# Extra GpSimd and Vector instructions on scratch tensors in the prologue, with two new semaphores

A Trainium2 kernel in raw Bass, reviewed for correctness before it was run.

## The reference

~~~python
import numpy as np
import jax
import jax.numpy as jnp
def _softmax(x, axis=-1):
    return jax.nn.softmax(x, axis=axis)
def _gelu(x):
    return jax.nn.gelu(x, approximate=True)
def _silu(x):
    return jax.nn.silu(x)
def _sigmoid(x):
    return jax.nn.sigmoid(x)
def _layernorm(x, axis=-1, eps=1e-05):
    m = jnp.mean(x, axis=axis, keepdims=True)
    v = jnp.var(x, axis=axis, keepdims=True)
    return (x - m) / jnp.sqrt(v + eps)
def _scatter_add(tgt, idx, src, axis=0):
    return tgt.at[idx].add(src)
def _segment_sum(src, seg, n):
    return jax.ops.segment_sum(src, seg, n)
kernel_name = 'mk_dlrm_tower_d1_rec_r8_172a84'
def setup_inputs(seed: int=0):
    np.random.seed(seed)
    _w = jnp.asarray
    def _rec_inputs():
        import jax
        import jax.numpy as jnp
        _tk = jax.random.key(seed)
        dense_ctx = jax.random.normal(jax.random.fold_in(_tk, 190), (512, 16), jnp.float32)
        ids = jnp.stack([jax.random.randint(jax.random.fold_in(_tk, 200 + f), (512,), 0, v, jnp.int32) for f, v in enumerate([12500, 1000, 1250, 1000, 125000, 12500, 1250, 1000, 1000, 12500, 12500, 125000, 12500, 1000, 12500, 1250, 125000, 1000, 1000, 1250, 125000, 12500, 125000, 1250, 12500, 12500, 125000, 125000, 125000, 1250, 12500, 1250, 1000, 1250, 1250, 12500, 12500, 12500, 1250])], axis=1)
        tbl_0 = 0.05 * jax.random.normal(jax.random.fold_in(_tk, 500 + 0), (12500, 16), jnp.float32)
        tbl_1 = 0.05 * jax.random.normal(jax.random.fold_in(_tk, 500 + 1), (1000, 16), jnp.float32)
        tbl_2 = 0.05 * jax.random.normal(jax.random.fold_in(_tk, 500 + 2), (1250, 16), jnp.float32)
        tbl_3 = 0.05 * jax.random.normal(jax.random.fold_in(_tk, 500 + 3), (1000, 16), jnp.float32)
        tbl_4 = 0.05 * jax.random.normal(jax.random.fold_in(_tk, 500 + 4), (125000, 16), jnp.float32)
        tbl_5 = 0.05 * jax.random.normal(jax.random.fold_in(_tk, 500 + 5), (12500, 16), jnp.float32)
        tbl_6 = 0.05 * jax.random.normal(jax.random.fold_in(_tk, 500 + 6), (1250, 16), jnp.float32)
        tbl_7 = 0.05 * jax.random.normal(jax.random.fold_in(_tk, 500 + 7), (1000, 16), jnp.float32)
        tbl_8 = 0.05 * jax.random.normal(jax.random.fold_in(_tk, 500 + 8), (1000, 16), jnp.float32)
        tbl_9 = 0.05 * jax.random.normal(jax.random.fold_in(_tk, 500 + 9), (12500, 16), jnp.float32)
        tbl_10 = 0.05 * jax.random.normal(jax.random.fold_in(_tk, 500 + 10), (12500, 16), jnp.float32)
        tbl_11 = 0.05 * jax.random.normal(jax.random.fold_in(_tk, 500 + 11), (125000, 16), jnp.float32)
        tbl_12 = 0.05 * jax.random.normal(jax.random.fold_in(_tk, 500 + 12), (12500, 16), jnp.float32)
        tbl_13 = 0.05 * jax.random.normal(jax.random.fold_in(_tk, 500 + 13), (1000, 16), jnp.float32)
        tbl_14 = 0.05 * jax.random.normal(jax.random.fold_in(_tk, 500 + 14), (12500, 16), jnp.float32)
        tbl_15 = 0.05 * jax.random.normal(jax.random.fold_in(_tk, 500 + 15), (1250, 16), jnp.float32)
        tbl_16 = 0.05 * jax.random.normal(jax.random.fold_in(_tk, 500 + 16), (125000, 16), jnp.float32)
        tbl_17 = 0.05 * jax.random.normal(jax.random.fold_in(_tk, 500 + 17), (1000, 16), jnp.float32)
        tbl_18 = 0.05 * jax.random.normal(jax.random.fold_in(_tk, 500 + 18), (1000, 16), jnp.float32)
        tbl_19 = 0.05 * jax.random.normal(jax.random.fold_in(_tk, 500 + 19), (1250, 16), jnp.float32)
        tbl_20 = 0.05 * jax.random.normal(jax.random.fold_in(_tk, 500 + 20), (125000, 16), jnp.float32)
        tbl_21 = 0.05 * jax.random.normal(jax.random.fold_in(_tk, 500 + 21), (12500, 16), jnp.float32)
        tbl_22 = 0.05 * jax.random.normal(jax.random.fold_in(_tk, 500 + 22), (125000, 16), jnp.float32)
        tbl_23 = 0.05 * jax.random.normal(jax.random.fold_in(_tk, 500 + 23), (1250, 16), jnp.float32)
        tbl_24 = 0.05 * jax.random.normal(jax.random.fold_in(_tk, 500 + 24), (12500, 16), jnp.float32)
        tbl_25 = 0.05 * jax.random.normal(jax.random.fold_in(_tk, 500 + 25), (12500, 16), jnp.float32)
        tbl_26 = 0.05 * jax.random.normal(jax.random.fold_in(_tk, 500 + 26), (125000, 16), jnp.float32)
        tbl_27 = 0.05 * jax.random.normal(jax.random.fold_in(_tk, 500 + 27), (125000, 16), jnp.float32)
        tbl_28 = 0.05 * jax.random.normal(jax.random.fold_in(_tk, 500 + 28), (125000, 16), jnp.float32)
        tbl_29 = 0.05 * jax.random.normal(jax.random.fold_in(_tk, 500 + 29), (1250, 16), jnp.float32)
        tbl_30 = 0.05 * jax.random.normal(jax.random.fold_in(_tk, 500 + 30), (12500, 16), jnp.float32)
        tbl_31 = 0.05 * jax.random.normal(jax.random.fold_in(_tk, 500 + 31), (1250, 16), jnp.float32)
        tbl_32 = 0.05 * jax.random.normal(jax.random.fold_in(_tk, 500 + 32), (1000, 16), jnp.float32)
        tbl_33 = 0.05 * jax.random.normal(jax.random.fold_in(_tk, 500 + 33), (1250, 16), jnp.float32)
        tbl_34 = 0.05 * jax.random.normal(jax.random.fold_in(_tk, 500 + 34), (1250, 16), jnp.float32)
        tbl_35 = 0.05 * jax.random.normal(jax.random.fold_in(_tk, 500 + 35), (12500, 16), jnp.float32)
        tbl_36 = 0.05 * jax.random.normal(jax.random.fold_in(_tk, 500 + 36), (12500, 16), jnp.float32)
        tbl_37 = 0.05 * jax.random.normal(jax.random.fold_in(_tk, 500 + 37), (12500, 16), jnp.float32)
        tbl_38 = 0.05 * jax.random.normal(jax.random.fold_in(_tk, 500 + 38), (1250, 16), jnp.float32)
        _rk = jax.random.fold_in(_tk, 7)
        W_top1 = 0.0606339 * jax.random.normal(jax.random.fold_in(_tk, 801), (272, 512), jnp.float32)
        W_top2 = 0.0441942 * jax.random.normal(jax.random.fold_in(_tk, 802), (512, 256), jnp.float32)
        W_top3 = 0.0625 * jax.random.normal(jax.random.fold_in(_tk, 803), (256, 1), jnp.float32)
        b_top1 = jnp.zeros((512,), jnp.float32)
        b_top2 = jnp.zeros((256,), jnp.float32)
        return (dense_ctx, ids, tbl_0, tbl_1, tbl_2, tbl_3, tbl_4, tbl_5, tbl_6, tbl_7, tbl_8, tbl_9, tbl_10, tbl_11, tbl_12, tbl_13, tbl_14, tbl_15, tbl_16, tbl_17, tbl_18, tbl_19, tbl_20, tbl_21, tbl_22, tbl_23, tbl_24, tbl_25, tbl_26, tbl_27, tbl_28, tbl_29, tbl_30, tbl_31, tbl_32, tbl_33, tbl_34, tbl_35, tbl_36, tbl_37, tbl_38, W_top1, b_top1, W_top2, b_top2, W_top3)
    dense_ctx, ids, tbl_0, tbl_1, tbl_2, tbl_3, tbl_4, tbl_5, tbl_6, tbl_7, tbl_8, tbl_9, tbl_10, tbl_11, tbl_12, tbl_13, tbl_14, tbl_15, tbl_16, tbl_17, tbl_18, tbl_19, tbl_20, tbl_21, tbl_22, tbl_23, tbl_24, tbl_25, tbl_26, tbl_27, tbl_28, tbl_29, tbl_30, tbl_31, tbl_32, tbl_33, tbl_34, tbl_35, tbl_36, tbl_37, tbl_38, W_top1, b_top1, W_top2, b_top2, W_top3 = _rec_inputs()
    def _L0_rec_setup():
        import jax, jax.numpy as jnp
        import numpy as np
        B, M, D = (1024, 39, 16)
        S1, S2 = (128, 128)
        def _cin_layer(x0, xk, W, b):
            out = jnp.einsum('bhd,bmd,shm->bsd', xk, x0, W) + b[None, :, None]
            return jax.nn.relu(out)
        key = jax.random.key(seed)
        k0, k1, k2 = jax.random.split(key, 3)
        x0 = jax.random.normal(k0, (B, M, D), dtype=jnp.float32)
        W1 = jax.random.normal(k1, (S1, M, M), dtype=jnp.float32) * 0.05
        b1 = jnp.zeros((S1,), dtype=jnp.float32)
        W2 = jax.random.normal(k2, (S2, S1, M), dtype=jnp.float32) * 0.05
        b2 = jnp.zeros((S2,), dtype=jnp.float32)
        return {'x0': x0, 'W1': W1, 'b1': b1, 'W2': W2, 'b2': b2}
    _L0_rec_all = _L0_rec_setup()
    _L0_rec_in = {k: v for k, v in _L0_rec_all.items() if k in ('W1', 'b1', 'W2', 'b2')}
    del _L0_rec_all
    return {'dense_ctx': dense_ctx, 'ids': ids, 'tbl_0': tbl_0, 'tbl_1': tbl_1, 'tbl_2': tbl_2, 'tbl_3': tbl_3, 'tbl_4': tbl_4, 'tbl_5': tbl_5, 'tbl_6': tbl_6, 'tbl_7': tbl_7, 'tbl_8': tbl_8, 'tbl_9': tbl_9, 'tbl_10': tbl_10, 'tbl_11': tbl_11, 'tbl_12': tbl_12, 'tbl_13': tbl_13, 'tbl_14': tbl_14, 'tbl_15': tbl_15, 'tbl_16': tbl_16, 'tbl_17': tbl_17, 'tbl_18': tbl_18, 'tbl_19': tbl_19, 'tbl_20': tbl_20, 'tbl_21': tbl_21, 'tbl_22': tbl_22, 'tbl_23': tbl_23, 'tbl_24': tbl_24, 'tbl_25': tbl_25, 'tbl_26': tbl_26, 'tbl_27': tbl_27, 'tbl_28': tbl_28, 'tbl_29': tbl_29, 'tbl_30': tbl_30, 'tbl_31': tbl_31, 'tbl_32': tbl_32, 'tbl_33': tbl_33, 'tbl_34': tbl_34, 'tbl_35': tbl_35, 'tbl_36': tbl_36, 'tbl_37': tbl_37, 'tbl_38': tbl_38, 'W_top1': W_top1, 'b_top1': b_top1, 'W_top2': W_top2, 'b_top2': b_top2, 'W_top3': W_top3, 'L0_rec_W1': _L0_rec_in['W1'], 'L0_rec_b1': _L0_rec_in['b1'], 'L0_rec_W2': _L0_rec_in['W2'], 'L0_rec_b2': _L0_rec_in['b2']}
def reference(dense_ctx, ids, tbl_0, tbl_1, tbl_2, tbl_3, tbl_4, tbl_5, tbl_6, tbl_7, tbl_8, tbl_9, tbl_10, tbl_11, tbl_12, tbl_13, tbl_14, tbl_15, tbl_16, tbl_17, tbl_18, tbl_19, tbl_20, tbl_21, tbl_22, tbl_23, tbl_24, tbl_25, tbl_26, tbl_27, tbl_28, tbl_29, tbl_30, tbl_31, tbl_32, tbl_33, tbl_34, tbl_35, tbl_36, tbl_37, tbl_38, W_top1, b_top1, W_top2, b_top2, W_top3, L0_rec_W1, L0_rec_b1, L0_rec_W2, L0_rec_b2):
    import jax
    import jax.numpy as jnp
    def _L0_rec_ref(x0, W1, b1, W2, b2):
        import jax, jax.numpy as jnp
        import numpy as np
        B, M, D = (1024, 39, 16)
        S1, S2 = (128, 128)
        def _cin_layer(x0, xk, W, b):
            out = jnp.einsum('bhd,bmd,shm->bsd', xk, x0, W) + b[None, :, None]
            return jax.nn.relu(out)
        x1 = _cin_layer(x0, x0, W1, b1)
        x2 = _cin_layer(x0, x1, W2, b2)
        p1 = x1.sum(axis=-1)
        p2 = x2.sum(axis=-1)
        return jnp.concatenate([p1, p2], axis=-1)
    e = jnp.stack([tbl_0[ids[:, 0]], tbl_1[ids[:, 1]], tbl_2[ids[:, 2]], tbl_3[ids[:, 3]], tbl_4[ids[:, 4]], tbl_5[ids[:, 5]], tbl_6[ids[:, 6]], tbl_7[ids[:, 7]], tbl_8[ids[:, 8]], tbl_9[ids[:, 9]], tbl_10[ids[:, 10]], tbl_11[ids[:, 11]], tbl_12[ids[:, 12]], tbl_13[ids[:, 13]], tbl_14[ids[:, 14]], tbl_15[ids[:, 15]], tbl_16[ids[:, 16]], tbl_17[ids[:, 17]], tbl_18[ids[:, 18]], tbl_19[ids[:, 19]], tbl_20[ids[:, 20]], tbl_21[ids[:, 21]], tbl_22[ids[:, 22]], tbl_23[ids[:, 23]], tbl_24[ids[:, 24]], tbl_25[ids[:, 25]], tbl_26[ids[:, 26]], tbl_27[ids[:, 27]], tbl_28[ids[:, 28]], tbl_29[ids[:, 29]], tbl_30[ids[:, 30]], tbl_31[ids[:, 31]], tbl_32[ids[:, 32]], tbl_33[ids[:, 33]], tbl_34[ids[:, 34]], tbl_35[ids[:, 35]], tbl_36[ids[:, 36]], tbl_37[ids[:, 37]], tbl_38[ids[:, 38]]], axis=1)
    z = _L0_rec_ref(e, L0_rec_W1, L0_rec_b1, L0_rec_W2, L0_rec_b2)
    z = z.reshape(z.shape[0], -1)
    h = jnp.concatenate([z, dense_ctx], axis=1)
    h = jnp.maximum(h @ W_top1 + b_top1, 0.0)
    h = jnp.maximum(h @ W_top2 + b_top2, 0.0)
    y = h @ W_top3
    return y
_drawn_inputs = setup_inputs
def setup_inputs(seed=0):
    import zlib
    import numpy as np
    out = dict(_drawn_inputs(seed))
    spreads = {'b_top1': (0.0, 0.1),
     'b_top2': (0.0, 0.1),
     'L0_rec_b1': (0.0, 0.1),
     'L0_rec_b2': (0.0, 0.1)}
    factors = {'tbl_0': 4.808,
     'tbl_1': 4.338,
     'tbl_2': 7.198,
     'tbl_3': 5.82,
     'tbl_4': 6.849,
     'tbl_5': 7.147,
     'tbl_6': 6.168,
     'tbl_7': 4.921,
     'tbl_8': 8.0,
     'tbl_9': 7.84,
     'tbl_10': 6.794,
     'tbl_11': 5.881,
     'tbl_12': 5.472,
     'tbl_14': 8.0,
     'tbl_15': 6.928,
     'tbl_16': 7.414,
     'tbl_17': 4.991,
     'tbl_18': 5.935,
     'tbl_19': 4.543,
     'tbl_20': 8.0,
     'tbl_21': 3.555,
     'tbl_22': 8.0,
     'tbl_23': 7.924,
     'tbl_24': 7.381,
     'tbl_25': 5.171,
     'tbl_26': 4.6,
     'tbl_27': 6.284,
     'tbl_28': 8.0,
     'tbl_29': 5.508,
     'tbl_30': 5.17,
     'tbl_31': 3.119,
     'tbl_32': 8.0,
     'tbl_33': 8.0,
     'tbl_34': 7.433,
     'tbl_35': 7.032,
     'tbl_36': 8.0,
     'tbl_37': 8.0,
     'tbl_38': 6.123,
     'tbl_13': 3.968}
    for name, (base, spread) in spreads.items():
        noise = np.random.default_rng([zlib.crc32(name.encode()), seed]).standard_normal(out[name].shape)
        drawn = base * np.exp(spread * noise) if base else spread * noise
        out[name] = jnp.asarray(drawn.astype(out[name].dtype))
    for name, factor in factors.items():
        out[name] = (out[name] * factor).astype(out[name].dtype)
    return out
~~~

## The kernel before

This version passed the check below.

~~~python
from contextlib import ExitStack
import concourse.bass as bass
from concourse import mybir
ALU = mybir.AluOpType
ACT = mybir.ActivationFunctionType
AX_X = mybir.AxisListType.X
F32 = mybir.dt.float32
F32R = mybir.dt.float32r
I32 = mybir.dt.int32
P = 128
B, M, D = 512, 39, 16
S = 128
TILES = B // P
QN = 4
DH = 2
DQ = D // QN
QH = QN // DH
N = DQ * P
CHUNKS = TILES * QN
SHIFTS = (M + 1) // 2 + 1
KG = P // M
L1_ROWS = KG * M
L1_TILES = SHIFTS // KG
X_ROWS = M + KG * L1_TILES - 1
MG = 4
HG = P // MG
J = M // MG
I = S // HG
SINGLE = M - MG * J
L2_TILES = I * J + SINGLE
XB = J + SINGLE
G3 = 3
JG = J // G3
GROUPS = L2_TILES // G3
G6 = 2
UNITS = -(-GROUPS // G6)
SPLIT_UNITS = [1, 3, 5]
WHOLE_UNITS = [u for u in range(UNITS) if u not in SPLIT_UNITS]
SPLIT = [k for k in range(GROUPS) if k // G6 in SPLIT_UNITS]
WHOLE = [k for k in range(GROUPS) if k // G6 not in SPLIT_UNITS]
RING = 2
WARM = 7
L1_FIRST = 3
H1, H2 = 512, 256
O1, O2 = H1 // P, H2 // P
DENSE = 16
SMALL = 6 + 2 * O2 + O1
def in_register(engine, value):
    return value if isinstance(value, int) else engine.snap(value)
def build(nc, dense_ctx, ids, tables, W_top1, b_top1, W_top2, b_top2, W_top3, W1, b1, W2, b2, out):
    assert SHIFTS == KG * L1_TILES and J % G3 == 0 and SINGLE == G3 and L2_TILES % G3 == 0
    assert I % G6 == 0 and GROUPS == G6 * (UNITS - 1) + 1
    assert UNITS == 7 and SPLIT_UNITS == [1, 3, 5]
    assert QN * len(WHOLE_UNITS) % RING == 0 and QN * len(SPLIT_UNITS) % RING == 0
    with ExitStack() as ctx:
        def sb(name, shape, dt=F32):
            return ctx.enter_context(nc.sbuf_tensor(name, shape, dt))
        def ps(name, shape):
            return ctx.enter_context(nc.psum_tensor(name, shape, F32))
        def sem(name):
            return ctx.enter_context(nc.semaphore(name))
        x_scratch = nc.dram_tensor("x_scratch", [CHUNKS, X_ROWS, N], F32)
        x1_scratch = nc.dram_tensor("x1_scratch", [2, S, N], F32)
        ident = sb("ident", [P, P])
        ids_sb = sb("ids_sb", [P, TILES, M], I32)
        dense_sb = sb("dense_sb", [P, TILES, DENSE])
        denseT = sb("denseT", [DENSE, TILES * P])
        emb = sb("emb", [P, M, D])
        xT = sb("xT", [DH * M, QN // DH, N])
        w1T = sb("w1T", [P, L1_TILES, S])
        w2T = sb("w2T", [P, len(WHOLE), G3, S])
        w2H = sb("w2H", [P, len(SPLIT), G3, S], F32R)
        w2L = sb("w2L", [P, len(SPLIT), G3, S], F32R)
        b1_sb = sb("b1_sb", [S, 1])
        b2_sb = sb("b2_sb", [S, 1])
        wt1a = sb("wt1a", [P, 2, H1])
        wt1b = sb("wt1b", [DENSE, H1])
        wt2 = sb("wt2", [P, O1, H2])
        wt3 = sb("wt3", [P, O2, 1])
        bt1 = sb("bt1", [P, O1])
        bt2 = sb("bt2", [P, O2])
        l1_a = sb("l1_a", [P, N])
        l1_b = sb("l1_b", [P, L1_TILES, N])
        x0_rep = sb("x0_rep", [P, XB, N])
        x1_rep = sb("x1_rep", [P, 2, I, N])
        whole = sb("whole", [P, RING, G6, G3, N])
        to_split = sb("to_split", [P, G6, G3, N])
        high = sb("high", [P, G6, G3, N], F32R)
        low = sb("low", [P, RING, G6, G3, N], F32R)
        x1 = sb("x1", [S, QN, DQ, P])
        x2 = sb("x2", [S, QN, DQ, P])
        p1 = sb("p1", [S, P])
        p2 = sb("p2", [S, 2, P])
        h1 = sb("h1", [P, O1, P])
        h2 = sb("h2", [P, O2, P])
        y_sb = sb("y_sb", [1, P])
        w2_raw = x0_rep[:].rearrange("p a n -> p (a n)")[:, 0:S * M].rearrange("p (h m) -> p h m", m=M)
        w2_packed = whole[:].rearrange("p a e c n -> p (a e c n)")[:, 0:I * J * P]
        w1_sym = x0_rep[:].rearrange("p a n -> p (a n)")[:, S * M:S * M + SHIFTS * M]
        w1_raw = x1_rep[:, 1, :, :].rearrange("p a n -> p (a n)")[:, 0:M * M]
        x1_ps = [ps(f"x1_ps{i}", [P, N]) for i in range(2)]
        x2_ps = [ps(f"x2_ps{i}", [P, N]) for i in range(2)]
        tr_ps = [ps(f"tr_ps{i}", [P, N]) for i in range(2)]
        h_ps = ps("h_ps", [P, N])
        y_ps = ps("y_ps", [P, N])
        last_h = [bank[:, 0:P] for bank in (h_ps, tr_ps[0], tr_ps[1], x1_ps[0])]
        ids_in = sem("ids_in")
        w1_in = sem("w1_in")
        w2_in = sem("w2_in")
        small_in = sem("small_in")
        ident_zero = sem("ident_zero")
        ident_ready = sem("ident_ready")
        gathered = sem("gathered")
        w1_symmetric = sem("w1_symmetric")
        w2_packed_act = sem("w2_packed_act")
        w2_packed_dve = sem("w2_packed_dve")
        w_turned = sem("w_turned")
        w_copied = sem("w_copied")
        w_low = sem("w_low")
        x_turned = sem("x_turned")
        x_copied = sem("x_copied")
        x_scratched = sem("x_scratched")
        l1_in = sem("l1_in")
        start_in = [[sem(f"start_in{g}_{part}") for part in range(2)] for g in range(2)]
        x0_rep_in = [sem(f"x0_rep_in{j}") for j in range(JG + 1)]
        x1_rep_in = [[sem(f"x1_rep_in{i}_{pair}") for pair in range(I // G6)] for i in range(2)]
        prod1_ready = sem("prod1_ready")
        l1_done = sem("l1_done")
        x1_ready = sem("x1_ready")
        x1_scratched = sem("x1_scratched")
        prod2_made = sem("prod2_made")
        high_ready = sem("high_ready")
        low_ready = sem("low_ready")
        whole_used = sem("whole_used")
        high_used = sem("high_used")
        low_used = sem("low_used")
        x2_ready = sem("x2_ready")
        p1_ready = sem("p1_ready")
        p2_ready = sem("p2_ready")
        h1_summed = sem("h1_summed")
        h1_ready = sem("h1_ready")
        h2_summed = sem("h2_summed")
        h2_ready = sem("h2_ready")
        y_summed = sem("y_summed")
        y_ready = sem("y_ready")
        y_out = sem("y_out")
        l1_parts = [(0, L1_TILES, l1_b[:], l1_in)]
        l1_parts0 = [(0, L1_FIRST, l1_b[:, 0:L1_FIRST, :], start_in[0][0]),
                     (L1_FIRST, L1_TILES, l1_b[:, L1_FIRST:, :], start_in[0][1])]
        l1_a1 = x2[:, 0, :, :].rearrange("s d b -> s (d b)")
        l1_parts1 = [(0, L1_FIRST, x2[:, 1:1 + L1_FIRST, :, :].rearrange("s q d b -> s q (d b)"), start_in[1][0]),
                     (L1_FIRST, L1_TILES,
                      whole[:, 1, :, :, :].rearrange("p e c n -> p (e c) n")[:, 0:L1_TILES - L1_FIRST, :],
                      start_in[1][1])]
        w1_tiles = [w1_sym[:, j * L1_ROWS:(j + 1) * L1_ROWS] for j in range(L1_TILES)]
        w2_tiles = [w2_packed[:, n * P:(n + 1) * P] for n in range(I * J)]
        w2_tiles += [w2_raw[:, :, J * MG + n] for n in range(SINGLE)]
        banks = [w1_tiles[0:3], w1_tiles[3:6], w1_tiles[6:7]]
        banks += [w2_tiles[n:n + G3] for n in range(0, L2_TILES, G3)]
        heights = [L1_ROWS] * 3 + [P] * GROUPS
        def pack_w2(engine_copy, k):
            g, i = divmod(k, I)
            dst = w2_packed[:, k * G3 * P:(k + 1) * G3 * P].rearrange("s (c h a) -> s c h a", c=G3, a=MG)
            src = w2_raw[:, i:S:I, 0:J * MG].rearrange("s h (a g c) -> s g c h a", a=MG, c=G3)[:, g]
            return engine_copy(dst, src)
        def bank_dst(n):
            if n < 3:
                return w1T[0:heights[n], 3 * n:3 * n + len(banks[n]), :]
            return w2H[:, SPLIT.index(n - 3)] if n - 3 in SPLIT else w2T[:, WHOLE.index(n - 3)]
        def bank_src(n):
            return tr_ps[n % 2][0:heights[n], 0:len(banks[n]) * S].rearrange("p (k s) -> p k s", s=S)
        BANKS = len(banks) + 1
        block = ctx.enter_context(nc.Block())
        @block.sync
        def _(sp):
            sp.dma_start(ids_sb[:], ids.rearrange("(t p) f -> p t f", p=P)).then_inc(ids_in, 16)
            sp.dma_start(w1_raw, W1.rearrange("s h m -> s (h m)")).then_inc(w1_in, 16)
            sp.dma_start(w2_raw, W2).then_inc(w2_in, 16)
            sp.dma_start(dense_sb[:], dense_ctx.rearrange("(t p) c -> p t c", p=P)).then_inc(small_in, 16)
            sp.dma_start(b1_sb[:], b1.rearrange("(s a) -> s a", a=1)).then_inc(small_in, 16)
            sp.dma_start(b2_sb[:], b2.rearrange("(s a) -> s a", a=1)).then_inc(small_in, 16)
            sp.dma_start(wt1a[:], W_top1[0:2 * P, :].rearrange("(k p) n -> p k n", p=P)).then_inc(small_in, 16)
            sp.dma_start(wt1b[:], W_top1[2 * P:2 * P + DENSE, :]).then_inc(small_in, 16)
            sp.dma_start(wt2[:], W_top2.rearrange("(k p) n -> p k n", p=P)).then_inc(small_in, 16)
            for vector, columns in ((W_top3.rearrange("k a -> (k a)"), wt3[:, :, 0]), (b_top1, bt1), (b_top2, bt2)):
                for k in range(vector.shape[0] // P):
                    sp.dma_start(columns[:, k:k + 1], vector[k * P:(k + 1) * P].rearrange("(p a) -> p a", a=1)
                                 ).then_inc(small_in, 16)
            def store_x_half(t, k, at):
                for base, rows in zip(at, (M, X_ROWS - M)):
                    dst = bass.AP(x_scratch, base + k * X_ROWS * N, [[N, rows], [QH * X_ROWS * N, DH], [1, N]])
                    sp.dma_start(dst, xT[0:DH * rows, k, :]).then_inc(x_scratched, 16)
            def store_x(t):
                at = [in_register(sp, (QN * t * X_ROWS + r0) * N) for r0 in (0, M)]
                sp.wait_ge(x_copied, QH * (t + 1))
                for k in range(QH):
                    store_x_half(t, k, at)
            def load_l1(t, q, factor=l1_a, parts=l1_parts):
                g = QN * t + q
                base = in_register(sp, g * X_ROWS * N)
                if q == 0 and not (isinstance(t, int) and t == 0):
                    sp.wait_ge(x_scratched, 16 * 2 * QH * (t + 1))
                sp.dma_start(factor[0:L1_ROWS, :],
                             bass.AP(x_scratch, base, [[N, M], [0, KG], [1, N]])).then_inc(parts[0][3], 16)
                for a, b, seconds, arrived in parts:
                    sp.dma_start(seconds[0:L1_ROWS, :, :],
                                 bass.AP(x_scratch, base + a * N, [[N, M], [L1_TILES * N, KG], [1, (b - a) * N]])
                                 ).then_inc(arrived, 16)
            def load_x0_rep(t, q, j):
                g = QN * t + q
                base = in_register(sp, g * X_ROWS * N)
                if not (isinstance(g, int) and g == 0):
                    used = UNITS * (g - 1) + (I // G6 * (j + 1) if j < JG else UNITS)
                    sp.wait_ge(prod2_made, used)
                if j < JG:
                    at, src = G3 * j * N, [[0, HG], [J * N, MG], [1, G3 * N]]
                else:
                    at, src = MG * J * N, [[0, P], [1, SINGLE * N]]
                sp.dma_start(x0_rep[:, G3 * j:G3 * (j + 1), :],
                             bass.AP(x_scratch, base + at, src)).then_inc(x0_rep_in[j], 16)
            def repeat_x1(t, q):
                g, par = QN * t + q, q % 2
                sp.wait_ge(x1_ready, g + 1)
                sp.dma_start(x1_scratch[par], x1[:, q, :, :].rearrange("s d b -> s (d b)")).then_inc(x1_scratched, 16)
                sp.wait_ge(x1_scratched, 16 * (g + 1))
                for pair in range(I // G6):
                    src = bass.AP(x1_scratch, (par * S + G6 * pair) * N, [[I * N, HG], [0, MG], [1, G6 * N]])
                    sp.dma_start(x1_rep[:, par, G6 * pair:G6 * (pair + 1), :], src
                                 ).then_inc(x1_rep_in[par][pair], 16)
            def step(t, q, ahead=True, ahead2=True, store_next=False):
                t1, q1 = (t, q + 1) if q + 1 < QN else (t + 1, 0)
                t2, q2 = (t, q + 2) if q + 2 < QN else (t + 1, q + 2 - QN)
                if ahead:
                    load_x0_rep(t1, q1, 0)
                    repeat_x1(t1, q1)
                    if ahead2:
                        load_l1(t2, q2)
                    for j in range(1, JG + 1):
                        load_x0_rep(t1, q1, j)
                if store_next:
                    store_x(t + 1)
            def store_y(t):
                at = in_register(sp, P * t)
                sp.wait_ge(y_ready, t + 1)
                sp.dma_start(bass.AP(out.tensor, at, [[P, 1], [1, P]]), y_sb[:]).then_inc(y_out, 16)
            sp.wait_ge(x_copied, 1)
            store_x_half(0, 0, (0, M * N))
            sp.wait_ge(x_scratched, 16 * 2)
            load_l1(0, 0, parts=l1_parts0)
            sp.wait_ge(x_copied, QH)
            store_x_half(0, 1, (0, M * N))
            sp.wait_ge(w_turned, BANKS)
            load_x0_rep(0, 0, 0)
            sp.wait_ge(x_scratched, 16 * 2 * QH)
            load_l1(0, 1, l1_a1, l1_parts1)
            repeat_x1(0, 0)
            for j in range(1, JG + 1):
                load_x0_rep(0, 0, j)
            step(0, 0)
            with sp.Fori(0, TILES - 1) as t:
                step(t, 1, store_next=True)
                step(t, 2)
                step(t, 3)
                step(t + 1, 0)
                store_y(t)
            step(TILES - 1, 1)
            step(TILES - 1, 2, ahead2=False)
            store_y(TILES - 1)
            sp.wait_ge(y_out, 16 * TILES)
        @block.gpsimd
        def _(pool):
            nc.gpsimd.memset(ident[:], 0.0).then_inc(ident_zero, 1)
            pool.wait_ge(ident_zero, 1)
            nc.gpsimd.affine_select(out=ident[:], in_=ident[:], compare_op=ALU.not_equal, fill=1.0, base=0,
                                    pattern=[[-1, P]], channel_multiplier=1).then_inc(ident_ready, 1)
            pool.wait_ge(ids_in, 16)
            for t in range(TILES):
                if t >= 1:
                    pool.wait_ge(x_turned, QH * t)
                for f in range(M):
                    nc.gpsimd.indirect_dma_start(
                        out=emb[:, f, :], out_offset=None, in_=tables[f],
                        in_offset=bass.IndirectOffsetOnAxis(ap=ids_sb[:, t, f:f + 1], axis=0)
                    ).then_inc(gathered, 16)
        @block.vector
        def _(dve):
            dve.wait_ge(w1_in, 16)
            def w1_run(first, count):
                return w1_raw[:, first:first + (count - 1) * (M + 1) + 1:M + 1]
            def w1_dst(k, h, count):
                at = k % L1_TILES * L1_ROWS + h * KG + k // L1_TILES
                return w1_sym[:, at:at + (count - 1) * KG + 1:KG]
            for k in range(SHIFTS):
                for h, m, count in ((0, k, M - k), (M - k, 0, k)):
                    if count == 0:
                        continue
                    if k in (0, SHIFTS - 2, SHIFTS - 1):
                        nc.vector.tensor_copy(w1_dst(k, h, count), w1_run(h * M + m, count)
                                              ).then_inc(w1_symmetric, 1)
                    else:
                        nc.vector.tensor_tensor(w1_dst(k, h, count), w1_run(h * M + m, count),
                                                w1_run(m * M + h, count), ALU.add).then_inc(w1_symmetric, 1)
            dve.wait_ge(w2_in, 16)
            for k in range(I * JG // 2, I * JG):
                pack_w2(nc.vector.tensor_copy, k).then_inc(w2_packed_dve, 1)
            for b, k in enumerate(SPLIT):
                dve.wait_ge(w_copied, k + 3 + 1)
                nc.vector.tensor_tensor(w2L[:, b], bank_src(k + 3), w2H[:, b].bitcast(F32),
                                        ALU.subtract).then_inc(w_low, 1)
            def products1(t, q, factor=l1_a, parts=l1_parts):
                g = QN * t + q
                for a, b, seconds, arrived in parts:
                    if parts is l1_parts:
                        dve.wait_ge(arrived, 16 * 2 * (g - 1))
                    else:
                        dve.wait_ge(arrived, 16 * (2 if a == 0 else 1))
                    nc.vector.tensor_tensor(
                        seconds[0:L1_ROWS, :, :], factor[0:L1_ROWS, None, :].to_broadcast([L1_ROWS, b - a, N]),
                        seconds[0:L1_ROWS, :, :], ALU.mult).then_inc(prod1_ready, 1)
            def product2(t, q, u):
                g, par = QN * t + q, q % 2
                j, pair = divmod(u, I // G6)
                if u < I // G6:
                    dve.wait_ge(x1_rep_in[par][u], 16 * (2 * t + q // 2 + 1))
                if pair == 0:
                    dve.wait_ge(x0_rep_in[j], 16 * (g + 1))
                if u in WHOLE_UNITS:
                    n = len(WHOLE_UNITS) * g + WHOLE_UNITS.index(u)
                    dst = whole[:, (len(WHOLE_UNITS) * q + WHOLE_UNITS.index(u)) % RING]
                    if not (isinstance(n, int) and n < RING):
                        dve.wait_ge(whole_used, n - RING + 1)
                else:
                    n = len(SPLIT_UNITS) * g + SPLIT_UNITS.index(u)
                    dst = to_split[:]
                    if not (isinstance(n, int) and n == 0):
                        dve.wait_ge(low_ready, n)
                x0_rows = x0_rep[:, None, G3 * j:G3 * (j + 1), :]
                if j < JG:
                    a = x1_rep[:, par, G6 * pair:G6 * (pair + 1), None, :].to_broadcast([P, G6, G3, N])
                    x0_rows = x0_rows.to_broadcast([P, G6, G3, N])
                else:
                    dst = dst[:, 0:1]
                    a = x1[:, q, :, :].rearrange("s d b -> s (d b)")[:, None, None, :].to_broadcast([P, 1, G3, N])
                nc.vector.tensor_tensor(dst, a, x0_rows, ALU.mult).then_inc(prod2_made, 1)
            def low_part(t, q, u):
                b = SPLIT_UNITS.index(u)
                n = len(SPLIT_UNITS) * (QN * t + q) + b
                slot = (len(SPLIT_UNITS) * q + b) % RING
                if not (isinstance(n, int) and n < RING):
                    dve.wait_ge(low_used, n - RING + 1)
                dve.wait_ge(high_ready, n + 1)
                nc.vector.tensor_tensor(low[:, slot], to_split[:], high[:].bitcast(F32),
                                        ALU.subtract).then_inc(low_ready, 1)
            def sum_d(dst, x, done):
                nc.vector.tensor_reduce(dst, x.rearrange("s q d b -> s b (q d)"), AX_X, ALU.add).then_inc(done, 1)
            def step(t, q, layer1_ahead=True, last=False, sum_x2_of=None):
                t1, q1 = (t, q + 1) if q + 1 < QN else (t + 1, 0)
                product2(t, q, 1)
                if layer1_ahead:
                    products1(t1, q1)
                    low_part(t, q, 1)
                    product2(t, q, 2)
                else:
                    product2(t, q, 2)
                    low_part(t, q, 1)
                if sum_x2_of is not None:
                    dve.wait_ge(x2_ready, QN * (sum_x2_of + 1))
                    sum_d(p2[:, 0, :], x2[:], p2_ready)
                product2(t, q, 3)
                product2(t, q, 4)
                low_part(t, q, 3)
                product2(t, q, 5)
                product2(t, q, 6)
                if q == 2:
                    dve.wait_ge(x1_ready, QN * (t + 1))
                    sum_d(p1[:], x1[:], p1_ready)
                if last:
                    dve.wait_ge(x2_ready, CHUNKS - 1)
                    sum_d(p2[:, 0, :], x2[:, 0:QN - 1], p2_ready)
                else:
                    product2(t1, q1, 0)
                low_part(t, q, 5)
            products1(0, 0, parts=l1_parts0)
            products1(0, 1, l1_a1, l1_parts1)
            product2(0, 0, 0)
            dve.wait_ge(l1_done, 2)
            step(0, 0, layer1_ahead=False)
            with dve.Fori(0, TILES - 1) as t:
                step(t, 1)
                step(t, 2)
                step(t, 3)
                step(t + 1, 0, sum_x2_of=t)
            step(TILES - 1, 1)
            step(TILES - 1, 2)
            step(TILES - 1, 3, layer1_ahead=False, last=True)
            dve.wait_ge(x2_ready, CHUNKS)
            sum_d(p2[:, 1, :], x2[:, 3:4], p2_ready)
        @block.scalar
        def _(act):
            act.wait_ge(w2_in, 16)
            for k in range(I * JG // 2):
                pack_w2(nc.scalar.copy, k).then_inc(w2_packed_act, 1)
            for n in range(len(banks)):
                act.wait_ge(w_turned, n + 1)
                nc.scalar.copy(bank_dst(n), bank_src(n)).then_inc(w_copied, 1)
            act.wait_ge(w_turned, BANKS)
            nc.scalar.copy(denseT[:], tr_ps[(BANKS - 1) % 2][0:DENSE, 0:TILES * P]).then_inc(w_copied, 1)
            act.wait_ge(small_in, 16 * SMALL)
            def copy_x(t):
                for k in range(QH):
                    act.wait_ge(x_turned, QH * t + k + 1)
                    if k == 0 and not (isinstance(t, int) and t == 0):
                        act.wait_ge(x_scratched, 16 * 2 * QH * t)
                    nc.scalar.copy(xT[:, k, :], tr_ps[k % 2][0:DH * M, :]).then_inc(x_copied, 1)
            def finish_x1(t, q):
                act.wait_ge(l1_done, QN * t + q + 1)
                nc.scalar.activation(x1[:, q, :, :].rearrange("s d b -> s (d b)"), x1_ps[q % 2][:], ACT.Relu,
                                     bias=b1_sb[:, 0:1]).then_inc(x1_ready, 1)
            def finish_x2(t, q):
                act.wait_ge(low_used, len(SPLIT_UNITS) * (QN * t + q + 1))
                nc.scalar.activation(x2[:, q, :, :].rearrange("s d b -> s (d b)"), x2_ps[q % 2][:], ACT.Relu,
                                     bias=b2_sb[:, 0:1]).then_inc(x2_ready, 1)
            def high_part(t, q, u):
                b = SPLIT_UNITS.index(u)
                n = len(SPLIT_UNITS) * (QN * t + q) + b
                if not (isinstance(n, int) and n == 0):
                    act.wait_ge(high_used, n)
                act.wait_ge(prod2_made, UNITS * (QN * t + q) + u + 1)
                nc.scalar.copy(high[:], to_split[:]).then_inc(high_ready, 1)
            def mlp_h1(t):
                act.wait_ge(h1_summed, t + 1)
                for o in range(O1):
                    nc.scalar.activation(h1[:, o, :], h_ps[:, o * P:(o + 1) * P], ACT.Relu,
                                         bias=bt1[:, o:o + 1]).then_inc(h1_ready, 1)
            def mlp_h2(t):
                act.wait_ge(h2_summed, t + 1)
                for o in range(O2):
                    nc.scalar.activation(h2[:, o, :], h_ps[:, o * P:(o + 1) * P], ACT.Relu,
                                         bias=bt2[:, o:o + 1]).then_inc(h2_ready, 1)
            def mlp_y(t):
                act.wait_ge(y_summed, t + 1)
                if not (isinstance(t, int) and t == 0):
                    act.wait_ge(y_out, 16 * t)
                nc.scalar.copy(y_sb[:], y_ps[0:1, 0:P]).then_inc(y_ready, 1)
            def step(t, q, layer1_ahead=True, copy_next=False, mlp_of=None):
                for u in SPLIT_UNITS:
                    high_part(t, q, u)
                    if u == 1:
                        if q > 0:
                            finish_x2(t, q - 1)
                        elif not isinstance(t, int):
                            finish_x2(t - 1, QN - 1)
                        if layer1_ahead:
                            t1, q1 = (t, q + 1) if q + 1 < QN else (t + 1, 0)
                            finish_x1(t1, q1)
                    if u == 3 and mlp_of is not None:
                        mlp_h1(mlp_of)
                    if u == 5 and mlp_of is not None:
                        mlp_h2(mlp_of)
                        mlp_y(mlp_of)
                if copy_next:
                    copy_x(t + 1)
            copy_x(0)
            finish_x1(0, 0)
            finish_x1(0, 1)
            step(0, 0, layer1_ahead=False)
            with act.Fori(0, TILES - 1) as t:
                step(t, 1, copy_next=True)
                step(t, 2)
                step(t, 3)
                step(t + 1, 0, mlp_of=t)
            step(TILES - 1, 1)
            step(TILES - 1, 2)
            step(TILES - 1, 3, layer1_ahead=False)
            finish_x2(TILES - 1, QN - 1)
            for o in range(O1):
                act.wait_ge(h1_summed, TILES - 1 + o + 1)
                nc.scalar.activation(h1[:, o, :], last_h[o], ACT.Relu, bias=bt1[:, o:o + 1]).then_inc(h1_ready, 1)
            act.wait_ge(h2_summed, TILES)
            for o in range(O2):
                nc.scalar.activation(h2[:, o, :], x2_ps[o][:, 0:P], ACT.Relu, bias=bt2[:, o:o + 1]
                                     ).then_inc(h2_ready, 1)
            mlp_y(TILES - 1)
        @block.tensor
        def _(pe):
            pe.wait_ge(ident_ready, 1)
            def copied(n):
                pe.wait_ge(w_copied, n + 1)
                if n - 3 in SPLIT:
                    pe.wait_ge(w_low, SPLIT.index(n - 3) + 1)
            for n, bank in enumerate(banks):
                if n == 0:
                    pe.wait_ge(w1_symmetric, 2 * SHIFTS - 1)
                if n == 3:
                    pe.wait_ge(w2_packed_act, I * JG // 2)
                    pe.wait_ge(w2_packed_dve, I * JG - I * JG // 2)
                if n >= 2:
                    copied(n - 2)
                for k, src in enumerate(bank):
                    last = nc.tensor.transpose(tr_ps[n % 2][0:heights[n], k * S:(k + 1) * S], src, ident[:])
                last.then_inc(w_turned, 1)
            pe.wait_ge(small_in, 16 * SMALL)
            copied(BANKS - 3)
            for t in range(TILES):
                last = nc.tensor.transpose(tr_ps[(BANKS - 1) % 2][0:DENSE, t * P:(t + 1) * P], dense_sb[:, t, :],
                                           ident[:])
            last.then_inc(w_turned, 1)
            copied(BANKS - 2)
            copied(BANKS - 1)
            def turn_x(t):
                pe.wait_ge(gathered, 16 * M * (t + 1))
                for k in range(QH):
                    for d in range(DQ):
                        src = emb[:].rearrange("b f (e d) -> b (f e) d", e=DH)[:, :, k * DQ + d]
                        last = nc.tensor.transpose(tr_ps[k][0:DH * M, d * P:(d + 1) * P], src, ident[:])
                    last.then_inc(x_turned, 1)
            def layer1(t, q, parts=l1_parts):
                g = QN * t + q
                if not (isinstance(g, int) and g < 2):
                    pe.wait_ge(x1_ready, g - 1)
                for n, (a, b, products, _) in enumerate(parts):
                    pe.wait_ge(prod1_ready, g + 3 if parts is l1_parts else 2 * g + n + 1)
                    for j in range(a, b):
                        last = nc.tensor.matmul(x1_ps[q % 2][:], w1T[0:L1_ROWS, j, :],
                                                products[0:L1_ROWS, j - a, :],
                                                start=(j == 0), stop=(j == L1_TILES - 1))
                last.then_inc(l1_done, 1)
            def tiles_of(u):
                return [(k, k - G6 * u, c) for k in range(G6 * u, min(G6 * (u + 1), GROUPS)) for c in range(G3)]
            def whole_unit(t, q, u):
                g = QN * t + q
                a = WHOLE_UNITS.index(u)
                slot = (len(WHOLE_UNITS) * q + a) % RING
                if u == 0 and not (isinstance(g, int) and g < 2):
                    pe.wait_ge(x2_ready, g - 1)
                pe.wait_ge(prod2_made, UNITS * g + u + 1)
                for k, e, c in tiles_of(u):
                    last = nc.tensor.matmul(x2_ps[q % 2][:], w2T[:, WHOLE.index(k), c, :], whole[:, slot, e, c, :],
                                            start=(k == 0 and c == 0), stop=False)
                last.then_inc(whole_used, 1)
            def high_unit(t, q, u):
                b = SPLIT_UNITS.index(u)
                pe.wait_ge(high_ready, len(SPLIT_UNITS) * (QN * t + q) + b + 1)
                for k, e, c in tiles_of(u):
                    for w in (w2L, w2H):
                        last = nc.tensor.matmul(x2_ps[q % 2][:], w[:, SPLIT.index(k), c, :], high[:, e, c, :],
                                                start=False, stop=False)
                last.then_inc(high_used, 1)
            def low_unit(t, q, u):
                b = SPLIT_UNITS.index(u)
                slot = (len(SPLIT_UNITS) * q + b) % RING
                pe.wait_ge(low_ready, len(SPLIT_UNITS) * (QN * t + q) + b + 1)
                for k, e, c in tiles_of(u):
                    last = nc.tensor.matmul(x2_ps[q % 2][:], w2H[:, SPLIT.index(k), c, :], low[:, slot, e, c, :],
                                            start=False, stop=(k == SPLIT[-1] and c == G3 - 1))
                last.then_inc(low_used, 1)
            def mlp_h1(t):
                pe.wait_ge(p1_ready, t + 1)
                pe.wait_ge(p2_ready, t + 1)
                for o in range(O1):
                    cols = slice(o * P, (o + 1) * P)
                    nc.tensor.matmul(h_ps[:, cols], wt1a[:, 0, cols], p1[:], start=True, stop=False)
                    nc.tensor.matmul(h_ps[:, cols], wt1a[:, 1, cols], p2[:, 0, :], start=False, stop=False)
                    last = nc.tensor.matmul(h_ps[:, cols], wt1b[:, cols], denseT[:, bass.ts(t, P)],
                                            start=False, stop=True)
                last.then_inc(h1_summed, 1)
            def last_mlp_h1():
                t = TILES - 1
                pe.wait_ge(p1_ready, t + 1)
                pe.wait_ge(p2_ready, t + 1)
                for o in range(O1):
                    cols = slice(o * P, (o + 1) * P)
                    nc.tensor.matmul(last_h[o], wt1a[:, 0, cols], p1[:], start=True, stop=False)
                    nc.tensor.matmul(last_h[o], wt1a[:, 1, cols], p2[:, 0, :], start=False, stop=False)
                    nc.tensor.matmul(last_h[o], wt1b[:, cols], denseT[:, t * P:(t + 1) * P], start=False, stop=False)
                pe.wait_ge(p2_ready, t + 2)
                for o in range(O1):
                    nc.tensor.matmul(last_h[o], wt1a[:, 1, o * P:(o + 1) * P], p2[:, 1, :],
                                     start=False, stop=True).then_inc(h1_summed, 1)
            def mlp_h2(t):
                pe.wait_ge(h1_ready, O1 * (t + 1))
                for o in range(O2):
                    cols = slice(o * P, (o + 1) * P)
                    for k in range(O1):
                        last = nc.tensor.matmul(h_ps[:, cols], wt2[:, k, cols], h1[:, k, :],
                                                start=(k == 0), stop=(k == O1 - 1))
                last.then_inc(h2_summed, 1)
            def last_mlp_h2():
                for k in range(O1):
                    pe.wait_ge(h1_ready, O1 * (TILES - 1) + k + 1)
                    for o in range(O2):
                        last = nc.tensor.matmul(x2_ps[o][:, 0:P], wt2[:, k, o * P:(o + 1) * P], h1[:, k, :],
                                                start=(k == 0), stop=(k == O1 - 1))
                last.then_inc(h2_summed, 1)
            def mlp_y(t):
                pe.wait_ge(h2_ready, O2 * (t + 1))
                for k in range(O2):
                    last = nc.tensor.matmul(y_ps[0:1, 0:P], wt3[:, k, :], h2[:, k, :],
                                            start=(k == 0), stop=(k == O2 - 1))
                last.then_inc(y_summed, 1)
            def step(t, q, layer1_ahead=True, last=False, turn_next=False, mlp_of=None):
                t1, q1 = (t, q + 1) if q + 1 < QN else (t + 1, 0)
                high_unit(t, q, 1)
                if layer1_ahead:
                    layer1(t1, q1)
                    low_unit(t, q, 1)
                    whole_unit(t, q, 2)
                else:
                    whole_unit(t, q, 2)
                    low_unit(t, q, 1)
                if mlp_of is not None:
                    mlp_h1(mlp_of)
                high_unit(t, q, 3)
                whole_unit(t, q, 4)
                low_unit(t, q, 3)
                if turn_next:
                    turn_x(t + 1)
                if mlp_of is not None:
                    mlp_h2(mlp_of)
                high_unit(t, q, 5)
                whole_unit(t, q, 6)
                if mlp_of is not None:
                    mlp_y(mlp_of)
                if not last:
                    whole_unit(t1, q1, 0)
                low_unit(t, q, 5)
            def keep_warm(count):
                for _ in range(count):
                    nc.tensor.matmul(h_ps[:], ident[:], wt1a[:, 0, :], start=True, stop=True)
            turn_x(0)
            keep_warm(WARM)
            layer1(0, 0, l1_parts0)
            layer1(0, 1, l1_parts1)
            whole_unit(0, 0, 0)
            step(0, 0, layer1_ahead=False)
            with pe.Fori(0, TILES - 1) as t:
                step(t, 1, turn_next=True)
                step(t, 2)
                step(t, 3)
                step(t + 1, 0, mlp_of=t)
            step(TILES - 1, 1)
            step(TILES - 1, 2)
            step(TILES - 1, 3, layer1_ahead=False, last=True)
            last_mlp_h1()
            last_mlp_h2()
            mlp_y(TILES - 1)
_INS = (["dense_ctx", "ids"] + [f"tbl_{f}" for f in range(M)]
        + ["W_top1", "b_top1", "W_top2", "b_top2", "W_top3", "L0_rec_W1", "L0_rec_b1", "L0_rec_W2", "L0_rec_b2"])
def kernel(**inputs):
    import numpy as _np
    import concourse.bacc as _bacc
    from concourse.bass_utils import run_bass_kernel_spmd as _run
    nc = _bacc.Bacc("TRN2", target_bir_lowering=False, num_devices=1)
    arrays, args = {}, []
    for name in _INS:
        a = _np.ascontiguousarray(inputs[name])
        arrays[f"in_{name}_dram"] = a
        args.append(nc.dram_tensor(f"in_{name}_dram", a.shape, mybir.dt.from_np(a.dtype), kind="ExternalInput").ap())
    out = nc.dram_tensor("out_0_dram", (B, 1), F32, kind="ExternalOutput").ap()
    build(nc, args[0], args[1], args[2:2 + M], *args[2 + M:], out)
    r = _run(nc, [arrays], core_ids=[0])
    return r.results[0]["out_0_dram"]
~~~

## The change

The change adds a short sequence before the main pipeline that exercises two instruction forms on buffers not yet in use. GpSimd zeroes `l1_b` and subtracts two of its overlapping views into a float32r slot of `low`. VectorE multiplies a PSUM bank, broadcast over three tiles, with an SBUF operand. Semaphores `probe` and `probe2` order the sequence, and the rest of the kernel then overwrites these buffers as before.

~~~diff
--- before.py
+++ after.py
@@ -104,8 +104,10 @@
         h_ps = ps("h_ps", [P, N])
         y_ps = ps("y_ps", [P, N])
         last_h = [bank[:, 0:P] for bank in (h_ps, tr_ps[0], tr_ps[1], x1_ps[0])]
         ids_in = sem("ids_in")
+        probe = sem("probe")
+        probe2 = sem("probe2")
         w1_in = sem("w1_in")
         w2_in = sem("w2_in")
         small_in = sem("small_in")
         ident_zero = sem("ident_zero")
@@ -272,8 +274,12 @@
             nc.gpsimd.memset(ident[:], 0.0).then_inc(ident_zero, 1)
             pool.wait_ge(ident_zero, 1)
             nc.gpsimd.affine_select(out=ident[:], in_=ident[:], compare_op=ALU.not_equal, fill=1.0, base=0,
                                     pattern=[[-1, P]], channel_multiplier=1).then_inc(ident_ready, 1)
+            nc.gpsimd.memset(l1_b[:], 0.0).then_inc(probe, 1)
+            pool.wait_ge(probe, 1)
+            nc.gpsimd.tensor_tensor(low[:, 0].rearrange("p e c n -> p (e c) n"), l1_b[:, 0:6, :], l1_b[:, 1:7, :], ALU.subtract).then_inc(probe, 1)
+            pool.wait_ge(probe, 2)
             pool.wait_ge(ids_in, 16)
             for t in range(TILES):
                 if t >= 1:
                     pool.wait_ge(x_turned, QH * t)
@@ -283,8 +289,13 @@
                         in_offset=bass.IndirectOffsetOnAxis(ap=ids_sb[:, t, f:f + 1], axis=0)
                     ).then_inc(gathered, 16)
         @block.vector
         def _(dve):
+            nc.vector.memset(x1_ps[0][:], 0.0).then_inc(probe2, 1)
+            dve.wait_ge(probe, 2)
+            dve.wait_ge(probe2, 1)
+            nc.vector.tensor_tensor(l1_b[:, 0:3, :], x1_ps[0][:, None, :].to_broadcast([P,3,N]), l1_b[:, 3:6, :], ALU.mult).then_inc(probe2, 1)
+            dve.wait_ge(probe2, 2)
             dve.wait_ge(w1_in, 16)
             def w1_run(first, count):
                 return w1_raw[:, first:first + (count - 1) * (M + 1) + 1:M + 1]
             def w1_dst(k, h, count):
~~~

## The check

The check is the build for the chip, then a run in the instruction-level simulator with its race detector on. The run must end, and the outputs must be finite and agree with the reference within bounds. The ways it can end:

A. it passes
B. a data race: two accesses to the same memory (SBUF, PSUM or DRAM) that nothing orders, a PSUM bank conflict among them
C. a semaphore race: a wait that different increments can meet, or an increment or clear that is not ordered with a wait and can change what the wait sees
D. deadlock or hang: instructions wait on each other for ever, whether the build finds the cycle, the simulator stops, or the run times out
E. NaN or inf turns up in an output or on the way
F. wrong values: finite, but they differ from the reference by more than the check allows
G. a read of memory that was never written or still holds another tile's data, or an access out of bounds
H. the build refuses the kernel: no space, an operand or instruction that the hardware rules do not allow, or a check of the builder such as low-precision accumulation
I. the chip stops the program with an error

## The review, before the run

**`l1_b` is the buffer with most accessors.**
- The GpSimd memset writes all 128 partitions and 7 tiles. `pool.wait_ge(probe, 1)` orders the GpSimd subtract that reads tiles 0:6 and 1:7.
- VectorE overwrites tiles 0:3 and reads 3:6 only after `dve.wait_ge(probe, 2)`, so it follows both the memset and the subtract's reads.
- The next writer is the SP DMA in `load_l1(0, 0, parts=l1_parts0)`. SP first waits on `x_copied`, which ACT raises after `x_turned`, which PE raises in `turn_x(0)`.
- PE gets there only after `pe.wait_ge(w1_symmetric, 2 * SHIFTS - 1)`. All 41 increments come from VectorE after `dve.wait_ge(probe2, 2)`, so the VectorE accesses are ordered.
- PE also waits on `gathered`. Those DMAs are issued after `pool.wait_ge(probe, 2)`, so the GpSimd accesses are ordered too.

**`low[:, 0]`.** GpSimd writes it once. The next writer is VectorE in `low_part(0, 0, 1)`, slot 0, which skips its `low_used` wait because n = 0. The earlier `dve.wait_ge(probe, 2)` still orders the two writes. PE reads the slot only after `low_ready`, so the zeros never reach a matmul.

**`x1_ps[0]`.**
- VectorE zeroes it and waits `probe2` ≥ 1 before reading it.
- PE first writes it in `layer1(0, 0, l1_parts0)`, behind the `w1_symmetric` chain. That matmul has `start=(j == 0)`, so neither the zeros nor stale written-bits matter.
- The warm-up matmuls go to `h_ps` and the transposes to `tr_ps`, which are other banks. The eight PSUM tensors are one 2 KiB bank each.
- The later use as `last_h[3]` is untouched.

**Aliases.** `w1_raw`, `w1_sym`, `w2_raw` and `w2_packed` live in `x1_rep`, `x0_rep` and `whole`. None overlaps `l1_b`, `low` or `x1_ps[0]`, so the early weight DMAs cannot collide with the added instructions.

**Semaphores.** `probe` is raised only by GpSimd, to 1 and then 2, with a wait between. `probe2` is raised only by VectorE in the same pattern. Neither is touched in a loop, and each wait value is reached by one fixed set of increments. About 51 semaphores are in use.

**Deadlock.** GpSimd needs only its own `ident_zero` and `probe` before it reaches 2. VectorE waits on GpSimd, and GpSimd waits on nothing from VectorE before that point. The gathers start later, but nothing counts on their time.

**Shapes.**
- L1_TILES = 21 // 3 = 7, so `l1_b[:, 0:6, :]` and `l1_b[:, 1:7, :]` are both [128, 6, 512].
- `low[:, 0]` is [128, 2, 3, 512] and merges to [128, 6, 512].
- The VectorE operands and output are all [128, 3, 512].

**Uninitialised reads and NaN.** The memsets cover every element read, including `l1_b` rows 117 to 127, which the DMAs never fill. The results are 0 − 0 and 0 × 0.

**Operand rules.** The VectorE instruction has one PSUM input and one SBUF input. The Trainium skill's PSUM page allows at most one tensor input from PSUM, so this is legal. The memset into PSUM is fp32, a 4-byte dtype, as that page requires. GpSimd touches only SBUF.

**Least trusted place.** This is the GpSimd `tensor_tensor` whose output is F32R while both inputs are F32. The passing version wrote this same dtype and subtraction from VectorE, so the builder accepts the mix there. No line shows it accepted from GpSimd. Plain fp32 `tensor_tensor` on that engine is ordinary, and no rule seen forbids a float32r output. The residual risk is a build refusal.

**Numerics.** Every touched buffer is fully rewritten, over the range used, before the real computation reads it. Outputs should match the earlier version.

Chances: A 0.86, B 0.02, C 0.01, D 0.01, E 0.005, F 0.01, G 0.01, H 0.07, I 0.005.

Forecast: A

## The result

The version passed the check.

## An earlier try

An earlier version of this change failed with a semaphore race:

~~~text
SemaphoreRace: Pool (I-393) waits for semaphore $101 probe >= 1, which can be met by DVE (I-869) (incremented it to 1) and also by Pool (I-391) (incremented it to 2): on hardware the wait may pass after either.
~~~

From that version to this one:

~~~diff
--- before.py
+++ after.py
@@ -106,6 +106,7 @@
         last_h = [bank[:, 0:P] for bank in (h_ps, tr_ps[0], tr_ps[1], x1_ps[0])]
         ids_in = sem("ids_in")
         probe = sem("probe")
+        probe2 = sem("probe2")
         w1_in = sem("w1_in")
         w2_in = sem("w2_in")
         small_in = sem("small_in")
@@ -289,9 +290,11 @@
                     ).then_inc(gathered, 16)
         @block.vector
         def _(dve):
-            nc.vector.memset(x1_ps[0][:], 0.0).then_inc(probe, 1)
-            dve.wait_ge(probe, 3)
-            nc.vector.tensor_tensor(l1_b[:, 0:3, :], x1_ps[0][:, None, :].to_broadcast([P,3,N]), l1_b[:, 3:6, :], ALU.mult).then_inc(probe, 1)
+            nc.vector.memset(x1_ps[0][:], 0.0).then_inc(probe2, 1)
+            dve.wait_ge(probe, 2)
+            dve.wait_ge(probe2, 1)
+            nc.vector.tensor_tensor(l1_b[:, 0:3, :], x1_ps[0][:, None, :].to_broadcast([P,3,N]), l1_b[:, 3:6, :], ALU.mult).then_inc(probe2, 1)
+            dve.wait_ge(probe2, 2)
             dve.wait_ge(w1_in, 16)
             def w1_run(first, count):
                 return w1_raw[:, first:first + (count - 1) * (M + 1) + 1:M + 1]
~~~

## Which parts matter

Each of these was run through the same check:

- the change without its part at lines 276 to 276 (from `pool.wait_ge(ids_in, 16)`) of the kernel before: deadlocked ("DeadlockException: Deadlock detected! / simulate(): machine quiescent with 31 timeline(s) still parked — deadlock: /   core 0 I-1334: parked on SemWait { wait: SyncWait { sync_type: semaphore, id: 112, ant_name: Some("w_turned"), wait_mode: sem_ge_imm, wait_value: Some(1), wait_reg: None }, receive_overhead_ns: 8 }")
- the change without its part at lines 287 to 287 (from `dve.wait_ge(w1_in, 16)`) of the kernel before: passed the check

## Why

**The semaphore split decides.** In the earlier try the VectorE memset of `x1_ps[0]` also raised `probe`. The tool named the fault: the Pool wait for `probe >= 1` could be met by a DVE increment as well as by Pool's own. GpSimd could then have passed before its own memset of `l1_b` had finished, and the subtract could have read unfinished memory.

With both engines raising `probe`, a value of 2 no longer told which instructions were done, so `pool.wait_ge(probe, 2)` was weak for the same reason. The message names only the wait for 1. In the passing version only GpSimd raises `probe` (1, then 2) and only VectorE raises `probe2`. Every wait value is therefore reached by one fixed set of increments.

**`l1_b`.**
- The GpSimd memset comes before the subtract through `pool.wait_ge(probe, 1)`.
- The subtract's reads come before the VectorE write of tiles 0:3 through `dve.wait_ge(probe, 2)`.
- The next writer is the SP load in `load_l1(0, 0, parts=l1_parts0)`. SP waits on `x_copied`, ACT on `x_turned`, and PE reaches `turn_x(0)` only after `pe.wait_ge(w1_symmetric, 2 * SHIFTS - 1)`.
- That wait is for 41, and there are exactly 41 increments, all issued after `dve.wait_ge(probe2, 2)`.
- That last VectorE wait is also new since the earlier try. The variant without it was not run.

**`low[:, 0]`.** GpSimd writes it before the gathers, because `pool.wait_ge(probe, 2)` stands in front of them. The first `low_part` on VectorE follows layer-1 data that came from the gathers through PE, ACT and SP. The version without the VectorE lines passed, so this path is enough without `dve.wait_ge(probe, 2)`.

**`x1_ps[0]`.** VectorE zeroes it, waits `probe2 >= 1`, and reads it. PE writes it first in `layer1(0, 0, l1_parts0)`, behind the same 41 increments. The matmul has `start=(j == 0)`, so the zeros are overwritten.

**Progress.** Without the GpSimd lines the kernel deadlocks. In code order, VectorE sits at `dve.wait_ge(probe, 2)` ahead of every `w1_symmetric` increment. PE waits on `w1_symmetric` ahead of its first `w_turned` increment. ACT's first `act.wait_ge(w_turned, n + 1)` asks for 1, which fits the parked wait that is printed. ACT therefore waits for PE, PE for VectorE, and VectorE for a `probe` that nothing raises. With the lines present, GpSimd reaches 2 without needing VectorE, so there is no cycle.

**Operand types.** The GpSimd subtract has float32 inputs and a float32r output. Both the full change and the version with only the GpSimd lines passed, so the build takes this form. The VectorE multiply has one PSUM input and one SBUF input, and the full change passed with it.

**Values.** The rows used of `l1_b`, all of `low[:, 0]` and all of `x1_ps[0]` are rewritten before the real computation reads them. Rows 117 to 127 of `l1_b` stay zero but are never read again, since every later access takes `0:L1_ROWS`.

**Not settled.** The results of the added instructions never reach an output, so the comparison with the reference says nothing about their values. No run removed `pool.wait_ge(probe, 1)`, `pool.wait_ge(probe, 2)` or either `probe2` wait alone.

## On a chip

The simulator pass does not show that a chip handles a GpSimd `tensor_tensor` with a float32r output in the same way, and nothing shown settles that. The results are overwritten before use, as the code shows, so a difference in their values would not reach the output.

## The review in hindsight

The forecast was right. The deciding step was the semaphore paragraph: "`probe` is raised only by GpSimd, to 1 and then 2, with a wait between." That is the property the earlier try lacked, and its message named the lack.

The deadlock paragraph also held. It found that GpSimd needs nothing from VectorE before `probe` reaches 2. The run without the GpSimd lines shows the other side: VectorE does depend on them.

The place trusted least, the float32r output on GpSimd, was left as a small chance of a build refusal. The result closes it for the build.

One point was narrower than it could be. For `low[:, 0]` the review gave only `dve.wait_ge(probe, 2)` as the order. The run without the VectorE lines passed, so the chain through `pool.wait_ge(probe, 2)` and the gathers orders those writes as well.

## What to carry to other kernels

When added instructions on two engines report progress through semaphores, check for every wait value that only one fixed set of increments can reach it. If two engines raise the same counter without order between them and a wait on it can be met by one engine's increment and also by the other's, give each its own semaphore or order the increments. When a wait is put ahead of an engine's existing work, confirm that its increments exist and that the engine raising them needs nothing behind that wait before it raises them; removing the producer here stopped the whole kernel. When scratch instructions borrow live buffers, trace each buffer to its next writer and find the increment, issued after the scratch work has finished, that the writer depends on.
